# A change to a kernel

A Trainium2 kernel in raw Bass. Each change is traced through the code before it is run; then its result is given, and at the end why.

## The inputs

From the reference program:

~~~python
kernel_name = 'mk_cond_resid_d4_seqx_r4_45e015'
~~~

The reference program's inputs, by name, type and shape:

~~~text
x: float32 [2, 1024, 256]
cond_1024: float32 [2, 256]
L0_cond_W_q: float32 [256, 256]
L0_cond_b_q: float32 [256]
L0_cond_W_kv: float32 [256, 512]
L0_cond_b_kv: float32 [512]
L0_cond_no_op_k: float32 [1, 16, 1, 16]
L0_cond_no_op_v: float32 [1, 16, 1, 16]
L0_cond_W_proj: float32 [256, 256]
L0_cond_b_proj: float32 [256]
L1_cond_router_w: float32 [8, 256]
L1_cond_router_t_w: float32 [8, 256]
L1_cond_router_bias: float32 [8]
L1_cond_sw1: float32 [512, 256]
L1_cond_sw3: float32 [512, 256]
L1_cond_sw2: float32 [256, 512]
L1_cond_rw1: float32 [8, 128, 256]
L1_cond_rw2: float32 [8, 256, 128]
L2_cond_weight_matrix: float32 [512, 256]
L2_cond_W_proj: float32 [256, 256]
L2_cond_b_proj: float32 [256]
L3_cond_Wx: float32 [256, 1024]
L3_cond_Wh: float32 [256, 1024]
L3_cond_b: float32 [1024]
~~~

## The kernel

This version passes the check below. Parts that the changes do not touch are left out, as marked.

~~~python
from contextlib import ExitStack
import concourse.bass as bass
from concourse import mybir
F32 = mybir.dt.float32
ALU = mybir.AluOpType
ACT = mybir.ActivationFunctionType
AX = mybir.AxisListType
P = 128
B, T, D = 2, 1024, 256
C = D // P
HEADS = 16
HS = 512
MS = HS // P
E = 8
G4 = 4 * D
TOP_K = 2
EPS = 1e-9
CT = 256
CHUNKS = T // CT
NT = B * CT
Q = NT // P
# ... lines 22 to 34 stand in the diff
    for name, width in (("cond", C * B), ("b_q", C), ("b_kv", 2 * C), ("no_k", C), ("no_v", C),
                        ("b_proj", C), ("b_proj2", C), ("router", C * E), ("router_t", C * E),
                        ("router_bias", E), ("head", C * HEADS), ("before", E * E), ("ident", 16)):
        SMALL[name] = (at, at + width)
# ... lines 39 to 46 stand in the diff
            return ctx.enter_context(nc.sbuf_tensor(name, shape, F32))
        def sem(name):
            return ctx.enter_context(nc.semaphore(name))
        xz_dram = nc.dram_tensor("xz_scratch", (B, T, G4), F32).ap()
        comb_dram = nc.dram_tensor("comb_scratch", (CHUNKS, NT * E), F32).ap()
        small_sb = sb("small_sb", [P, N_SMALL])
# ... lines 53 to 63 stand in the diff
        wx_sb = sb("wx_sb", [P, C, G4])
        wh_sb = sb("wh_sb", [P, C, G4])
# ... lines 66 to 78 left out
        before = part("before", "p (e f) -> p e f", e=E)
        ident = part("ident")
        stream = sb("stream", [P, C, B, T])
# ... lines 82 to 94 left out
        x1 = sb("x1", [P, C, NT])
        x2 = sb("x2", [P, C, NT])
        x3 = sb("x3", [P, C, NT])
# ... lines 98 to 102 left out
        s_top = sb("s_top", [P, Q, E])
        top = sb("top", [P, Q, E])
        den = sb("den", [P, Q])
        den_eps = sb("den_eps", [P, Q])
        den_inv = sb("den_inv", [P, Q])
        den_ok = sb("den_ok", [P, Q])
        inv_ok = sb("inv_ok", [P, Q])
        half_bad = sb("half_bad", [P, Q])
        comb_a = sb("comb_a", [P, Q, E])
        comb_b = sb("comb_b", [P, Q, E])
        comb = sb("comb", [P, Q, E])
# ... lines 114 to 123 stand in the diff
        bank = [ctx.enter_context(nc.psum_tensor(f"bank{n}", [P, 512], F32)) for n in range(8)]
        t_if_b = bank[3][:, 0:3 * HC].rearrange("p (g c r) -> p g c r", g=3, r=32)
        t_c_b = bank[4][:, 0:HC].rearrange("p (c r) -> p c r", r=32)
        cell_b = bank[5][:, 0:4 * C * B].rearrange("p (v q k) -> p v q k", v=2, k=2)
        g_pairs = bank[6][:, 0:4 * C * B].rearrange("p (v q k) -> p v q k", v=2, k=2)
# ... lines 129 to 136 stand in the diff
        heads_made = sem("heads_made")
        u_made = sem("u_made")
# ... lines 139 to 141 left out
        rep_made = sem("rep_made")
        d_made = sem("d_made")
# ... lines 144 to 149 stand in the diff
        comb_out = sem("comb_out")
        comb_stored = sem("comb_stored")
        comb_in = sem("comb_in")
        up_made = sem("up_made")
        sig_out = sem("sig_out")
        gated_out = sem("gated_out")
        shared_out = sem("shared_out")
        hid_made = sem("hid_made")
        gelu_out = sem("gelu_out")
        expert_out = sem("expert_out")
        moe_made = sem("moe_made")
        x2_out = sem("x2_out")
        lin_made = sem("lin_made")
        x3_out = sem("x3_out")
        x3_kept = sem("x3_kept")
        xz_made = sem("xz_made")
        xz_out = sem("xz_out")
        xz_stored = [sem(f"xz_stored{q}") for q in range(Q)]
# ... lines 168 to 170 left out
        t_if = sem("t_if")
        t_c = sem("t_c")
        t_o = sem("t_o")
# ... lines 174 to 177 left out
        cell = sem("cell")
        cell_tanh = sem("cell_tanh")
        hid = sem("hid")
        staged_clear = sem("staged_clear")
# ... lines 182 to 252 stand in the diff
            act.dma_start(wu_sb[:], wu).then_inc(w_in["wu"], 16)
            act.dma_start(stream[:, :, :, :], x).then_inc(x_in, 16)
            act.wait_ge(small_in, 16)
            act.wait_ge(u_made, 1)
            for m in range(C):
                nc.scalar.activation(u_act[:, m, :], bank[4][:, m * B:(m + 1) * B], ACT.Gelu,
                                     bias=b_proj2[:, m:m + 1]).then_inc(u_out, 1)
            act.wait_ge(setup_out, 5)
            with act.Fori(0, CHUNKS) as i:
                act.wait_ge(d_made, i + 1)
                for b in range(B):
                    nc.scalar.activation(w1[:, b, :], bank[0][0:HEADS, b * CT:(b + 1) * CT], ACT.Sigmoid,
                                         bias=score_b[:, b:b + 1]).then_inc(w1_out, 1)
# ... lines 266 to 295 stand in the diff
                return ap.unsqueeze(2).to_broadcast([P, C, B])
# ... lines 297 to 300 left out
            nc.vector.tensor_tensor(kv[:, :, :], bank[0][:, 0:2 * C * B].rearrange("p (m b) -> p m b", b=B),
                                    b_kv.unsqueeze(2).to_broadcast([P, 2 * C, B]), ALU.add).then_inc(kv_out, 1)
# ... lines 303 to 307 left out
            for dst, src in ((k_heads, k_diff), (v_heads, v_diff)):
                for m in range(C):
                    nc.vector.tensor_tensor(dst[:, m, :, :],
                                            head[:, m, :].unsqueeze(1).to_broadcast([P, B, HEADS]),
                                            src[:, m, :].unsqueeze(2).to_broadcast([P, B, HEADS]),
                                            ALU.mult).then_inc(heads_made, 1)
# ... lines 314 to 318 left out
            nc.vector.tensor_tensor(attn_b[:, :], bank[2][:, 8:8 + C], b_proj, ALU.add).then_inc(setup_out, 1)
# ... lines 320 to 324 left out
                                  bank[5][:, 0:C * B]).then_inc(setup_out, 1)
# ... lines 326 to 331 stand in the diff
                        out=x1[:, c, :].rearrange("p (b t) -> p b t", b=B),
                        in0=bank[1 + c][:, :].rearrange("p (b t) -> p b t", b=B), scalar=attn_b[:, c:c + 1],
                        in1=stream[:, c, :, bass.ds(i * CT, CT)], op0=ALU.add, op1=ALU.add).then_inc(x1_out, 1)
                steps = 11
                done = [0]
                def step(ins):
                    done[0] += 1
                    ins.then_inc(top_step, 1)
                    dve.wait_ge(top_step, i * steps + done[0])
                rivals = sel[:, :, :].unsqueeze(2).to_broadcast([P, Q, E, E])
                own = sel[:, :, :].unsqueeze(3).to_broadcast([P, Q, E, E])
# ... lines 343 to 350 left out
                step(nc.vector.tensor_reduce(rank[:, :, :], beats[:, :, :, :], AX.X, ALU.add))
                nc.vector.tensor_scalar(top[:, :, :], rank[:, :, :], float(TOP_K), None, ALU.is_lt)
                step(nc.vector.scalar_tensor_tensor(out=s_top[:, :, :], in0=rank[:, :, :], scalar=float(TOP_K),
                                                    in1=s_all[:, :, :], op0=ALU.is_lt, op1=ALU.mult))
                step(nc.vector.tensor_reduce(den[:, :], s_top[:, :, :], AX.X, ALU.add))
                nc.vector.tensor_scalar(den_ok[:, :], den[:, :], EPS, None, ALU.is_gt)
                step(nc.vector.tensor_scalar(den_eps[:, :], den[:, :], EPS, None, ALU.add))
                nc.vector.tensor_scalar(half_bad[:, :], den_ok[:, :], -1.0 / TOP_K, 1.0 / TOP_K, ALU.mult, ALU.add)
                step(nc.vector.reciprocal(den_inv[:, :], den_eps[:, :]))
                nc.vector.tensor_tensor(comb_b[:, :, :], top[:, :, :],
                                        half_bad[:, :].unsqueeze(2).to_broadcast([P, Q, E]), ALU.mult)
# ... lines 362 to 415 stand in the diff
                    dve.wait_ge(z_c, now)
                    nc.vector.transpose(bank[4][:, 0:HC], bank[1][:, 0:HC]).then_inc(t_c, 1)
                    dve.wait_ge(a_if, now)
                    dve.wait_ge(cell, now)
                    nc.vector.tensor_tensor(if_act[:, par, 0, :, 1], if_act[:, par, 1, :, 0],
                                            cell_b[:, 1 - par, :, 1], ALU.mult).then_inc(kept, 1)
                    dve.wait_ge(z_o, now)
                    nc.vector.transpose(bank[3][:, 2 * HC:3 * HC], bank[2][:, 0:HC]).then_inc(t_o, 1)
                    dve.wait_ge(a_c, now)
                    dve.wait_ge(kept, now)
                    nc.vector.tensor_tensor_scan(cell_b[:, par, :, :].rearrange("p q k -> p (q k)"),
                                                 g_pairs[:, par, :, :].rearrange("p q k -> p (q k)"),
                                                 if_act[:, par, 0, :, :].rearrange("p q k -> p (q k)"), 0.0,
                                                 ALU.mult, ALU.add).then_inc(cell, 1)
                    dve.wait_ge(cell_tanh, now)
                    dve.wait_ge(a_o, now)
                    if u == 0:
# ... lines 433 to 438 stand in the diff
            pe.wait_ge(w_in["wproj2"], 16)
            for m in range(C):
                for c in range(C):
                    last = nc.tensor.matmul(bank[4][:, m * B:(m + 1) * B], wproj2_sb[:, c, m * P:(m + 1) * P],
                                            cond[:, c, :], start=(c == 0), stop=(c == C - 1))
            last.then_inc(u_made, 1)
            pe.wait_ge(w_in["wkv"], 16)
            for m in range(2 * C):
                for c in range(C):
                    last = nc.tensor.matmul(bank[0][:, m * B:(m + 1) * B], wkv_sb[:, c, m * P:(m + 1) * P],
                                            cond[:, c, :], start=(c == 0), stop=(c == C - 1))
            last.then_inc(kv_made, 1)
            pe.wait_ge(w_in["wq"], 16)
            pe.wait_ge(heads_made, 2 * C)
            for c in range(C):
                for m in range(C):
                    last = nc.tensor.matmul(bank[1][:, c * B * HEADS:(c + 1) * B * HEADS],
# ... lines 456 to 458 left out
            last.then_inc(setup_made, 1)
# ... lines 460 to 463 left out
            pe.wait_ge(w_in["wproj"], 16)
            for c in range(C):
                for m in range(C):
                    last = nc.tensor.matmul(bank[2][:, 8 + c:9 + c], wproj_sb[:, m, c * P:(c + 1) * P],
                                            no_v[:, m:m + 1], start=(m == 0), stop=(m == C - 1))
            last.then_inc(setup_made, 1)
            for b in range(B):
                for m in range(C):
                    last = nc.tensor.matmul(bank[3][0:HEADS, b * D:(b + 1) * D], v_heads[:, m, b, :],
                                            wproj_sb[:, m, :], start=(m == 0), stop=(m == C - 1))
            last.then_inc(setup_made, 1)
            pe.wait_ge(w_in["wu"], 16)
            pe.wait_ge(u_out, C)
            for c in range(C):
                for m in range(C):
                    last = nc.tensor.matmul(bank[5][:, c * B:(c + 1) * B], wu_sb[:, m, c * P:(c + 1) * P],
                                            u_act[:, m, :], start=(m == 0), stop=(m == C - 1))
            last.then_inc(setup_made, 1)
# ... lines 482 to 484 left out
            with pe.Fori(0, CHUNKS) as i:
                for b in range(B):
                    for c in range(C):
                        last = nc.tensor.matmul(bank[0][0:HEADS, b * CT:(b + 1) * CT], score_w[:, c, b, :],
                                                stream[:, c, b, bass.ds(i * CT, CT)],
                                                start=(c == 0), stop=(c == C - 1))
                last.then_inc(d_made, 1)
                pe.wait_ge(w1_out, i * B + B)
                for c in range(C):
                    for b in range(B):
                        last = nc.tensor.matmul(bank[1 + c][:, b * CT:(b + 1) * CT],
                                                value_w[:, b, c * P:(c + 1) * P], w1[:, b, :],
                                                start=True, stop=True)
                    last.then_inc(attn_made, 1)
                pe.wait_ge(x1_out, i * C + C)
                for q in range(Q):
                    for c in range(C):
                        nc.tensor.matmul(bank[3][:, q * E:(q + 1) * E], x1[:, c, q * P:(q + 1) * P],
                                         router[:, c, :], start=(c == 0), stop=False)
                    for c in range(C):
# ... lines 505 to 571 stand in the diff
                        pe.wait_ge(staged_in[n], both)
                    for z, g0, g1, _, taken in groups:
                        pe.wait_ge(taken, now)
                        for j in range(J):
                            last = nc.tensor.matmul(
                                z[32 * j:32 * j + B, 0:(g1 - g0) * HC].rearrange("p (g m) -> p g m", m=HC),
                                ident[:, k:k + HU + 1:HU], staged_v[:, n, g0:g1, j, :],
# ... lines 579 to 584 stand in the diff
                            for j in range(J):
                                last = nc.tensor.matmul(
                                    z[32 * j:32 * j + B, 0:(g1 - g0) * HC].rearrange("p (g m) -> p g m", m=HC),
# ... lines 588 to 594 stand in the diff
    import concourse.bacc as bacc
    from concourse.bass_utils import run_bass_kernel_spmd
    a = {k: np.asarray(v) for k, v in inputs.items()}
    def fold_rows(w):
        n = w.shape[1]
        return w.reshape(4, 2, 32, n).transpose(0, 2, 1, 3).reshape(P, C, n)
    def fold_cols(w):
        n = w.shape[0]
        return w.reshape(n, 4, 2, 32).transpose(0, 2, 1, 3).reshape(n, D)
    def plain_rows(w):
        return w.reshape(-1, P, w.shape[1]).transpose(1, 0, 2)
# ... lines 606 to 609 left out
    before = (np.arange(E)[None, :] < np.arange(E)[:, None]).astype(f).reshape(1, E * E)
    parts = {
# ... lines 612 to 614 left out
        "no_k": vector(a["L0_cond_no_op_k"].reshape(-1)),
        "no_v": vector(a["L0_cond_no_op_v"].reshape(-1)),
        "b_proj": fold_rows(a["L0_cond_b_proj"].reshape(D, 1)),
        "b_proj2": vector(a["L2_cond_b_proj"]),
        "router": fold_rows(a["L1_cond_router_w"].T),
        "router_t": fold_rows(a["L1_cond_router_t_w"].T),
        "router_bias": np.broadcast_to(a["L1_cond_router_bias"][None, :], (P, E)),
        "head": plain_rows(heads),
# ... lines 623 to 639 stand in the diff
        "wx": fold_rows(a["L3_cond_Wx"]),
        "wh": fold_rows(a["L3_cond_Wh"]),
        "bias_z": np.broadcast_to(a["L3_cond_b"][None, :], (P, G4)),
# ... lines 643 to 645 left out
    for name in _INS:
        v = np.ascontiguousarray(arrays[name])
        feed[f"in_{name}"] = v
        args.append(nc.dram_tensor(f"in_{name}", v.shape, mybir.dt.from_np(v.dtype), kind="ExternalInput").ap())
    args.append(nc.dram_tensor("out_y", (P, C, B, T), F32, kind="ExternalOutput").ap())
# ... lines 651 to 655 left out
~~~

## The check

Each version is built for the chip and then run in the instruction-level simulator with its race detector on. The run must end, and the outputs must be finite and agree with the reference within bounds. A version can fail by a data race, a semaphore race, a deadlock, NaN or inf, wrong values, a read of memory that it has not written, or a refusal by the build. The simulator fills memory that was never written with NaN and refuses most reads of bytes that still belong to an earlier tile.

## Change 1, to the kernel above

~~~diff
--- before.py
+++ after.py
@@ -22,13 +22,24 @@
 HALVES = CT // P
 XZ_COLS = 512
 NXZ = Q * (G4 // XZ_COLS)
+Q_ORDER = tuple(range(0, Q, HALVES)) + tuple(q for q in range(Q) if q % HALVES)
+LIN_BANKS = (4, 7)
 U = 8
 ITERS = T // U
 HU = U // 2
 J = 4
 HC = D // J
 GI, GF, GO, GC = 0, 1, 2, 3
-STORES = 8
+CITERS = CT // U
+STORES = 2
+UPS = 2 * MS + E
+UNITS = MS + E
+OUTS = UNITS // 2
+JOBS = UPS + C * OUTS
+GATE_ITERS = 2
+REST_ITERS = CITERS - JOBS - GATE_ITERS
+DOWN = 2 * UPS
+assert HU == Q and C == 2 and REST_ITERS > 0
 SMALL = {}
 def _pack_small():
     at = 0
@@ -39,8 +50,7 @@
         at += width
     return at
 N_SMALL = _pack_small()
-def cond_stack_kernel(nc, x, small, wkv, wq, wproj, sw1, sw3, sw2, rw1, rw2, wu, we, wproj2, wx, wh,
-                      bias_z, y):
+def cond_stack_kernel(nc, x, small, wkv, wq, wproj, moe, wu, we, wproj2, wx, wh, bias_z, y):
     ctx = ExitStack()
     with ctx:
         def sb(name, shape):
@@ -53,11 +63,7 @@
         wkv_sb = sb("wkv_sb", [P, C, 2 * D])
         wq_sb = sb("wq_sb", [P, C, D])
         wproj_sb = sb("wproj_sb", [P, C, D])
-        sw1_sb = sb("sw1_sb", [P, C, HS])
-        sw3_sb = sb("sw3_sb", [P, C, HS])
-        sw2_sb = sb("sw2_sb", [P, MS, D])
-        rw1_sb = sb("rw1_sb", [P, E, C, P])
-        rw2_sb = sb("rw2_sb", [P, E, D])
+        moe_sb = sb("moe_sb", [P, 2 * JOBS, P])
         wu_sb = sb("wu_sb", [P, C, D])
         we_sb = sb("we_sb", [P, C, D])
         wproj2_sb = sb("wproj2_sb", [P, C, D])
@@ -114,10 +120,11 @@
         comb_all = sb("comb_all", [P, NT, E])
         sig = sb("sig", [P, 2, NT])
         gated = sb("gated", [P, 2, NT])
-        shared = sb("shared", [P, MS, NT])
-        expert = sb("expert", [P, E, NT])
+        gate_in = sb("gate_in", [P, NT])
+        hidden = sb("hidden", [P, UNITS, NT])
         xz_sb = sb("xz_sb", [P, Q, G4])
         staged = sb("staged", [P, 2, 4, D])
+        blocks = sb("blocks", [P, 2, P])
         h_ring = sb("h_ring", [P, U, C, B])
         if_act = sb("if_act", [P, 2, 2, C * B, 2])
         o_act = sb("o_act", [P, 2, C * B])
@@ -129,8 +136,8 @@
         c_tanh = bank[6][:, 4 * C * B:6 * C * B].rearrange("p (v q) -> p v q", v=2)
         small_in = sem("small_in")
         x_in = sem("x_in")
-        w_in = {n: sem(f"{n}_in") for n in ("wkv", "wq", "wproj", "sw1", "sw3", "sw2", "rw1", "rw2", "wu",
-                                            "we", "wproj2", "wx", "wh", "bias_z")}
+        w_in = {n: sem(f"{n}_in") for n in ("wkv", "wq", "wproj", "up", "down", "wu", "we", "wproj2",
+                                            "wx", "wh", "bias_z")}
         kv_made = sem("kv_made")
         kv_out = sem("kv_out")
         diff_made = sem("diff_made")
@@ -144,6 +151,7 @@
         w1_out = sem("w1_out")
         attn_made = sem("attn_made")
         x1_out = sem("x1_out")
+        x1_kept = sem("x1_kept")
         route_made = sem("route_made")
         s_out = sem("s_out")
         top_step = sem("top_step")
@@ -182,71 +190,134 @@
         staged_in = [sem(f"staged_in{n}") for n in range(2)]
         staged_used = [sem(f"staged_used{n}") for n in range(2)]
         added = sem("added")
+        block_in = [sem(f"block_in{n}") for n in range(2)]
+        block_used = [sem(f"block_used{n}") for n in range(2)]
+        job_taken = sem("job_taken")
+        side_sig = sem("side_sig")
+        side_gated = sem("side_gated")
+        side_gelu = sem("side_gelu")
         y_stored = sem("y_stored")
         block = ctx.enter_context(nc.Block())
         @block.sync
         def _(sp):
             sp.dma_start(small_sb[:, :], small).then_inc(small_in, 16)
             for name, dst, src in (("wkv", wkv_sb, wkv), ("wq", wq_sb, wq), ("wproj", wproj_sb, wproj),
-                                   ("sw1", sw1_sb, sw1), ("sw3", sw3_sb, sw3), ("rw1", rw1_sb, rw1),
-                                   ("sw2", sw2_sb, sw2), ("rw2", rw2_sb, rw2), ("we", we_sb, we),
+                                   ("up", moe_sb[:, 0:DOWN, :], moe[:, 0:DOWN, :]),
+                                   ("down", moe_sb[:, DOWN:, :], moe[:, DOWN:, :]), ("we", we_sb, we),
                                    ("wx", wx_sb, wx), ("bias_z", bias_z_sb, bias_z), ("wh", wh_sb, wh)):
                 sp.dma_start(dst[:], src).then_inc(w_in[name], 16)
             with sp.Fori(0, CHUNKS) as i:
                 sp.wait_ge(comb_out, i + 1)
                 sp.dma_start(comb_dram[bass.ds(i, 1), :].rearrange("a (q p e) -> p (a q) e", q=Q, e=E),
                              comb[:, :, :]).then_inc(comb_stored, 16)
-                sp.wait_ge(comb_stored, i * 16 + 16)
+            sp.wait_ge(comb_stored, 16 * (CHUNKS + 1))
+            def spread(m):
                 sp.dma_start(comb_all[:, :, :].rearrange("p n e -> p (n e)"),
-                             comb_dram[bass.ds(i, 1), :].partition_broadcast(P).rearrange("p a n -> p (a n)")
+                             comb_dram[bass.ds(m, 1), :].partition_broadcast(P).rearrange("p a n -> p (a n)")
                              ).then_inc(comb_in, 16)
+            def gate_inputs(m):
+                rows = [sp.snap(m * CT + half * P) for half in range(HALVES)]
+                tiles = [sp.snap(m * NXZ + 2 * (at + 1)) for at in range(Q)]
+                stored = sp.snap(m * 16 + 32)
+                for at, q in enumerate(Q_ORDER):
+                    b, half = q // HALVES, q % HALVES
+                    sp.wait_ge(xz_out, tiles[at])
+                    if half == 0:
+                        for n in range(2):
+                            sp.dma_start(staged[b * HU:(b + 1) * HU, n, :, :].rearrange("p g d -> p (g d)"),
+                                         xz_sb[n * HU:(n + 1) * HU, q, :]).then_inc(staged_in[n], 16)
+                    sp.dma_start(xz_dram[b, bass.ds(rows[half], P), :],
+                                 xz_sb[:, q, :]).then_inc(xz_stored[q], 16)
                 for q in range(Q):
-                    b, half = q // HALVES, q % HALVES
-                    sp.wait_ge(xz_out, i * NXZ + 2 * (q + 1))
-                    sp.dma_start(xz_dram[b, bass.ds(i * CT + half * P, P), :],
-                                 xz_sb[:, q, :]).then_inc(xz_stored[q], 16)
-            def stage(step, n):
+                    sp.wait_ge(xz_stored[q], stored)
+            def stage(used, n, at):
+                sp.wait_ge(staged_used[n], used)
                 for b in range(B):
                     sp.dma_start(staged[b * HU:(b + 1) * HU, n, :, :].rearrange("p g d -> p (g d)"),
-                                 xz_dram[b, bass.ds(step, HU), :]).then_inc(staged_in[n], 16)
-            for q in range(Q):
-                sp.wait_ge(xz_stored[q], 16 * (CHUNKS + 1))
+                                 xz_dram[b, bass.ds(at, HU), :]).then_inc(staged_in[n], 16)
+            def bring(used, n, block_):
+                sp.wait_ge(block_used[n], used)
+                sp.dma_start(blocks[:, n, :], moe_sb[:, bass.ds(block_, 1), :].rearrange("p a n -> p (a n)")
+                             ).then_inc(block_in[n], 16)
+            def rounds(i, first, length, job=None):
+                with sp.Fori(0, length) as k:
+                    at = [sp.snap(i * CT + k * U + (first * U + U + n * HU)) for n in range(2)]
+                    used = sp.snap(i * CITERS + k + (first + 1))
+                    if job is not None:
+                        jobs = sp.snap(i * JOBS + k + (job + 1))
+                        block_ = [sp.snap(k * 2 + (2 * job + n)) for n in range(2)]
+                    for n in range(2):
+                        stage(used, n, at[n])
+                        if job is not None:
+                            bring(jobs, n, block_[n])
+            per_store = CITERS // STORES
+            def store(i, piece):
+                at, count = sp.snap(i * CT + piece * per_store * U), sp.snap(
+                    i * CITERS + ((piece + 1) * per_store + 1))
+                sp.wait_ge(added, count)
+                sp.dma_start(y[:, :, :, bass.ds(at, per_store * U)],
+                             stream[:, :, :, bass.ds(at, per_store * U)]).then_inc(y_stored, 16)
+            spread(0)
+            sp.wait_ge(w_in["up"], 16)
+            for n in range(2):
+                bring(1, n, n)
             sp.wait_ge(staged_clear, 1)
-            for n in range(2):
-                stage(n * HU, n)
-            per_store = ITERS // STORES
-            def store(at, first):
-                sp.wait_ge(added, first + 1)
-                sp.dma_start(y[:, :, :, bass.ds(at, T // STORES)],
-                             stream[:, :, :, bass.ds(at, T // STORES)]).then_inc(y_stored, 16)
-            with sp.Fori(0, STORES - 1) as o:
-                with sp.Fori(0, per_store) as k:
-                    for n in range(2):
-                        sp.wait_ge(staged_used[n], o * per_store + k + 1)
-                        stage((o * per_store + k + 1) * U + n * HU, n)
-                store(o * (T // STORES), (o + 1) * per_store)
-            with sp.Fori(0, per_store - 1) as k:
+            gate_inputs(0)
+            with sp.Fori(0, CHUNKS - 1) as i:
+                chunk_ = sp.snap(i + 1)
+                sp.wait_ge(w_in["down"], 16)
+                sp.wait_ge(expert_out, i * E + E)
+                spread(chunk_)
+                assert per_store == UPS
+                rounds(i, 0, UPS, 1)
+                store(i, 0)
+                rounds(i, UPS, GATE_ITERS)
+                rounds(i, UPS + GATE_ITERS, C * OUTS - 1, UPS + 1)
+                jobs = sp.snap(i * JOBS + (JOBS + 1))
                 for n in range(2):
-                    sp.wait_ge(staged_used[n], k + (STORES - 1) * per_store + 1)
-                    stage((k + (STORES - 1) * per_store + 1) * U + n * HU, n)
-            store((STORES - 1) * (T // STORES), ITERS)
-            sp.wait_ge(y_stored, 16 * STORES)
+                    bring(jobs, n, n)
+                rounds(i, CITERS - REST_ITERS - 1, REST_ITERS)
+                store(i, 1)
+                used = sp.snap(i * CITERS + CITERS)
+                for n in range(2):
+                    sp.wait_ge(staged_used[n], used)
+                gate_inputs(i + 1)
+            for piece in range(STORES):
+                rounds(CHUNKS - 1, piece * per_store, per_store - piece)
+                store(CHUNKS - 1, piece)
+            sp.wait_ge(y_stored, 16 * STORES * CHUNKS)
         @block.gpsimd
         def _(pool):
             pool.sem_inc(x3_kept, 1)
             for q in range(Q):
                 pool.sem_inc(xz_stored[q], 16)
             pool.sem_inc(added, 1)
+            pool.sem_inc(comb_stored, 16)
+            pool.sem_inc(x1_kept, 1)
+            for n in range(2):
+                pool.sem_inc(block_used[n], 1)
+            pool.sem_inc(job_taken, 1)
             pool.memset(staged[:, :, :, :], 0.0).then_inc(staged_clear, 1)
             with pool.Fori(0, CHUNKS) as i:
-                pool.wait_ge(x3_out, i * (C * B) + C * B)
+                pool.wait_ge(x1_out, i * C + C)
                 pool.tensor_copy(stream[:, :, :, bass.ds(i * CT, CT)],
+                                 x1[:, :, :].rearrange("p c (b t) -> p c b t", b=B)).then_inc(x1_kept, 1)
+            def keep(m):
+                pool.wait_ge(x3_out, m * (C * B) + C * B)
+                pool.tensor_copy(stream[:, :, :, bass.ds(m * CT, CT)],
                                  x3[:, :, :].rearrange("p c (b t) -> p c b t", b=B)).then_inc(x3_kept, 1)
-            with pool.Fori(0, ITERS) as i:
-                pool.wait_ge(hid, i * U + U + 1)
-                out = stream[:, :, :, bass.ds(i * U, U)].rearrange("p c b t -> p (c b) t")
+            def add(it):
+                pool.wait_ge(hid, it * U + U + 1)
+                out = stream[:, :, :, bass.ds(it * U, U)].rearrange("p c b t -> p (c b) t")
                 pool.tensor_tensor(out, out, h_ring[:, :, :, :].rearrange("p u c b -> p (c b) u"),
                                    ALU.add).then_inc(added, 1)
+            keep(0)
+            with pool.Fori(0, CHUNKS - 1) as i:
+                with pool.Fori(0, CITERS) as k:
+                    add(i * CITERS + k)
+                keep(i + 1)
+            with pool.Fori(0, CITERS) as k:
+                add(k + (CHUNKS - 1) * CITERS)
         @block.scalar
         def _(act):
             act.dma_start(wproj2_sb[:], wproj2).then_inc(w_in["wproj2"], 16)
@@ -266,30 +337,51 @@
                 act.wait_ge(route_made, i + 1)
                 nc.scalar.activation(s_all[:, :, :].rearrange("p q e -> p (q e)"), bank[3][:, 0:Q * E],
                                      ACT.Sigmoid).then_inc(s_out, 1)
-                for m in range(MS):
-                    act.wait_ge(up_made, i * MS + m + 1)
-                    if m >= 2:
-                        act.wait_ge(gated_out, i * MS + m - 1)
-                    nc.scalar.activation(sig[:, m % 2, :], bank[4 + 2 * (m % 2)][:, :],
-                                         ACT.Sigmoid).then_inc(sig_out, 1)
-                for e in range(E):
-                    act.wait_ge(hid_made, i * E + e + 1)
-                    nc.scalar.activation(expert[:, e, :], bank[e % 4][:, :], ACT.Gelu).then_inc(gelu_out, 1)
-            act.preload_act_table_set("sigmoid_and_others")
-            with act.Fori(0, ITERS) as i:
-                count = [act.snap(i * U + u + 1) for u in range(U + 1)]
+            for m in range(MS):
+                act.wait_ge(up_made, m + 1)
+                if m >= 2:
+                    act.wait_ge(gated_out, m - 1)
+                nc.scalar.activation(sig[:, m % 2, :], bank[4 + 2 * (m % 2)][:, :],
+                                     ACT.Sigmoid).then_inc(sig_out, 1)
+            for e in range(E):
+                act.wait_ge(hid_made, e + 1)
+                nc.scalar.activation(hidden[:, MS + e, :], bank[e % 4][:, :], ACT.Gelu).then_inc(gelu_out, 1)
+            def steps(it, side=None):
+                begun = [act.snap(it * U + u + 2) for u in range(U)]
                 for u in range(U):
-                    par = u % 2
-                    act.wait_ge(t_if, count[u + 1])
+                    if side and u in side:
+                        side[u]()
+                    par, now = u % 2, begun[u]
+                    act.wait_ge(t_if, now)
                     nc.scalar.activation(if_act[:, par, :, :, 0], t_if_b[:, 0:2, :, 0:B],
                                          ACT.Sigmoid).then_inc(a_if, 1)
-                    act.wait_ge(t_c, count[u + 1])
+                    act.wait_ge(t_c, now)
                     nc.scalar.activation(g_pairs[:, par, :, 1], t_c_b[:, :, 0:B], ACT.Tanh).then_inc(a_c, 1)
-                    act.wait_ge(t_o, count[u + 1])
+                    act.wait_ge(t_o, now)
                     nc.scalar.activation(o_act[:, par, :], t_if_b[:, 2, :, 0:B], ACT.Sigmoid).then_inc(a_o, 1)
-                    act.wait_ge(cell, count[u + 1])
+                    act.wait_ge(cell, now)
                     nc.scalar.activation(c_tanh[:, par, :], cell_b[:, par, :, 1],
                                          ACT.Tanh).then_inc(cell_tanh, 1)
+            act.preload_act_table_set("sigmoid_and_others")
+            with act.Fori(0, CHUNKS - 1) as i:
+                with act.Fori(0, MS) as m:
+                    def side_sigmoid():
+                        act.wait_ge(job_taken, i * UPS + m * 2 + 2)
+                        nc.scalar.activation(sig[:, 0, :], gate_in[:, :], ACT.Sigmoid).then_inc(side_sig, 1)
+                    steps(i * CITERS + m * 2)
+                    steps(i * CITERS + m * 2 + 1, {0: side_sigmoid})
+                with act.Fori(0, E) as k:
+                    steps(i * CITERS + k + 2 * MS)
+                def side_gelus():
+                    act.wait_ge(job_taken, i * UPS + UPS + 1)
+                    nc.scalar.activation(hidden[:, MS:UNITS, :], hidden[:, MS:UNITS, :],
+                                         ACT.Gelu).then_inc(side_gelu, 1)
+                    act.preload_act_table_set("sigmoid_and_others")
+                steps(i * CITERS + UPS, {0: side_gelus})
+                with act.Fori(0, CITERS - UPS - 1) as k:
+                    steps(i * CITERS + k + (UPS + 1))
+            with act.Fori(0, CITERS) as k:
+                steps(k + (CHUNKS - 1) * CITERS)
         @block.vector
         def _(dve):
             def pairs(ap):
@@ -326,6 +418,7 @@
             dve.wait_ge(setup_out, 5)
             dve.wait_ge(x_in, 16)
             with dve.Fori(0, CHUNKS) as i:
+                dve.wait_ge(x1_kept, i + 1)
                 for c in range(C):
                     dve.wait_ge(attn_made, i * C + c + 1)
                     nc.vector.scalar_tensor_tensor(
@@ -362,54 +455,67 @@
                 step(nc.vector.tensor_tensor(inv_ok[:, :], den_inv[:, :], den_ok[:, :], ALU.mult))
                 step(nc.vector.tensor_tensor(comb_a[:, :, :], s_top[:, :, :],
                                              inv_ok[:, :].unsqueeze(2).to_broadcast([P, Q, E]), ALU.mult))
+                dve.wait_ge(comb_stored, i * 16 + 16)
                 nc.vector.tensor_tensor(comb[:, :, :], comb_a[:, :, :], comb_b[:, :, :],
                                         ALU.add).then_inc(comb_out, 1)
                 assert done[0] == steps
-                for m in range(MS):
-                    pair = 4 + 2 * (m % 2)
-                    dve.wait_ge(sig_out, i * MS + m + 1)
-                    nc.vector.tensor_tensor(gated[:, m % 2, :], sig[:, m % 2, :], bank[pair][:, :],
-                                            ALU.mult).then_inc(gated_out, 1)
-                    dve.wait_ge(gated_out, i * MS + m + 1)
-                    nc.vector.tensor_tensor(shared[:, m, :], gated[:, m % 2, :], bank[pair + 1][:, :],
-                                            ALU.mult).then_inc(shared_out, 1)
-                dve.wait_ge(comb_in, i * 16 + 16)
-                for e in range(E):
-                    dve.wait_ge(gelu_out, i * E + e + 1)
-                    nc.vector.tensor_tensor(expert[:, e, :], expert[:, e, :], comb_all[:, :, e],
-                                            ALU.mult).then_inc(expert_out, 1)
+            for m in range(MS):
+                pair = 4 + 2 * (m % 2)
+                dve.wait_ge(sig_out, m + 1)
+                nc.vector.tensor_tensor(gated[:, m % 2, :], sig[:, m % 2, :], bank[pair][:, :],
+                                        ALU.mult).then_inc(gated_out, 1)
+                dve.wait_ge(gated_out, m + 1)
+                nc.vector.tensor_tensor(hidden[:, m, :], gated[:, m % 2, :], bank[pair + 1][:, :],
+                                        ALU.mult).then_inc(shared_out, 1)
+            def scale(e):
+                nc.vector.tensor_tensor(hidden[:, MS + e, :], hidden[:, MS + e, :], comb_all[:, :, e],
+                                        ALU.mult).then_inc(expert_out, 1)
+            def layer2(m, c, src):
+                nc.vector.scalar_tensor_tensor(out=x2[:, c, :].rearrange("p (b t) -> p b t", b=B),
+                                               in0=src[:, :].rearrange("p (b t) -> p b t", b=B),
+                                               scalar=1.0 / (1 + TOP_K),
+                                               in1=stream[:, c, :, bass.ds(m * CT, CT)], op0=ALU.mult,
+                                               op1=ALU.add).then_inc(x2_out, 1)
+            def finish(m):
+                dve.wait_ge(x3_kept, m + 1)
                 for c in range(C):
-                    dve.wait_ge(moe_made, i * C + c + 1)
-                    nc.vector.scalar_tensor_tensor(out=x2[:, c, :], in0=bank[4 + c][:, :],
-                                                   scalar=1.0 / (1 + TOP_K), in1=x1[:, c, :], op0=ALU.mult,
-                                                   op1=ALU.add).then_inc(x2_out, 1)
-                dve.wait_ge(x3_kept, i + 1)
-                for c in range(C):
-                    dve.wait_ge(lin_made, i * C + c + 1)
+                    dve.wait_ge(lin_made, m * C + c + 1)
                     for b in range(B):
                         cols = slice(b * CT, (b + 1) * CT)
-                        nc.vector.scalar_tensor_tensor(out=x3[:, c, cols], in0=bank[6 + c][:, cols],
+                        nc.vector.scalar_tensor_tensor(out=x3[:, c, cols], in0=bank[LIN_BANKS[c]][:, cols],
                                                        scalar=cond_out[:, c, b:b + 1], in1=x2[:, c, cols],
                                                        op0=ALU.add, op1=ALU.add).then_inc(x3_out, 1)
                 for n in range(NXZ):
-                    q, g = n // 2, n % 2
+                    q, g = Q_ORDER[n // 2], n % 2
                     cols = slice(g * XZ_COLS, (g + 1) * XZ_COLS)
                     if g == 0:
-                        dve.wait_ge(xz_stored[q], i * 16 + 16)
-                    dve.wait_ge(xz_made, i * NXZ + n + 1)
+                        dve.wait_ge(xz_stored[q], m * 16 + 16)
+                    dve.wait_ge(xz_made, m * NXZ + n + 1)
                     nc.vector.tensor_tensor(xz_sb[:, q, cols], bank[n % 4][:, :], bias_z_sb[:, cols],
                                             ALU.add).then_inc(xz_out, 1)
-            dve.wait_ge(xz_out, CHUNKS * NXZ)
+            dve.wait_ge(comb_in, 16)
+            for e in range(E):
+                dve.wait_ge(gelu_out, e + 1)
+                scale(e)
+            dve.wait_ge(x1_kept, CHUNKS + 1)
+            for c in range(C):
+                dve.wait_ge(moe_made, c + 1)
+                layer2(0, c, bank[4 + c])
+            dve.wait_ge(w_in["bias_z"], 16)
+            finish(0)
+            dve.wait_ge(xz_out, NXZ)
             nc.vector.memset(bank[0][:, :], 0.0).then_inc(t_if, 1)
             nc.vector.memset(bank[1][:, :], 0.0).then_inc(t_c, 1)
             nc.vector.memset(bank[2][:, :], 0.0).then_inc(t_o, 1)
             nc.vector.memset(bank[6][:, 0:6 * C * B], 0.0)
             nc.vector.memset(bank[5][:, 0:4 * C * B], 0.0).then_inc(cell, 1)
             nc.vector.tensor_copy(h_ring[:, U - 1, :, :], cond).then_inc(hid, 1)
-            with dve.Fori(0, ITERS) as i:
-                added_count = dve.snap(i + 1)
-                count = [dve.snap(i * U + u + 1) for u in range(U)]
+            def steps(it, side=None):
+                added_count = dve.snap(it + 1)
+                count = [dve.snap(it * U + u + 1) for u in range(U)]
                 for u in range(U):
+                    if side and u in side:
+                        side[u]()
                     par, now = u % 2, count[u]
                     dve.wait_ge(z_if, now)
                     nc.vector.transpose(bank[3][:, 0:2 * HC], bank[0][:, 0:2 * HC]).then_inc(t_if, 1)
@@ -433,6 +539,52 @@
                         dve.wait_ge(added, added_count)
                     nc.vector.tensor_tensor(h_ring[:, u, :, :].rearrange("p c b -> p (c b)"), o_act[:, par, :],
                                             c_tanh[:, par, :], ALU.mult).then_inc(hid, 1)
+            def job_made(i, k):
+                dve.wait_ge(block_used[1], i * JOBS + k + 2)
+            with dve.Fori(0, CHUNKS - 1) as i:
+                with dve.Fori(0, MS) as m:
+                    def take_gate():
+                        job_made(i, m * 2)
+                        nc.vector.tensor_copy(gate_in[:, :], bank[7][:, :]).then_inc(job_taken, 1)
+                    def side_gate():
+                        dve.wait_ge(side_sig, i * MS + m + 1)
+                        nc.vector.tensor_tensor(gated[:, 0, :], sig[:, 0, :], gate_in[:, :],
+                                                ALU.mult).then_inc(side_gated, 1)
+                    def take_shared():
+                        job_made(i, m * 2 + 1)
+                        dve.wait_ge(side_gated, i * MS + m + 1)
+                        nc.vector.tensor_tensor(hidden[:, bass.ds(m, 1), :].rearrange("p a n -> p (a n)"),
+                                                gated[:, 0, :], bank[7][:, :], ALU.mult).then_inc(job_taken, 1)
+                    steps(i * CITERS + m * 2, {U - 1: take_gate})
+                    steps(i * CITERS + m * 2 + 1, {2: side_gate, U - 1: take_shared})
+                with dve.Fori(0, E) as e:
+                    def take_expert():
+                        job_made(i, e + 2 * MS)
+                        nc.vector.tensor_copy(hidden[:, bass.ds(e + MS, 1), :].rearrange("p a n -> p (a n)"),
+                                              bank[7][:, :]).then_inc(job_taken, 1)
+                    steps(i * CITERS + e + 2 * MS, {U - 1: take_expert})
+                def side_scale(e):
+                    def run():
+                        if e == 0:
+                            dve.wait_ge(side_gelu, i + 1)
+                            dve.wait_ge(comb_in, i * 16 + 32)
+                        scale(e)
+                    return run
+                steps(i * CITERS + UPS, {e + 1: side_scale(e) for e in range(U - 1)})
+                steps(i * CITERS + UPS + 1, {e + 1 - U: side_scale(e) for e in range(U - 1, E)})
+                for c in range(C):
+                    def take_out():
+                        job_made(i, UPS + c * OUTS + OUTS - 1)
+                        layer2(i + 1, c, bank[7])
+                    first = UPS + GATE_ITERS + c * OUTS
+                    with dve.Fori(0, OUTS - 1) as k:
+                        steps(i * CITERS + k + first)
+                    steps(i * CITERS + first + OUTS - 1, {U - 1: take_out})
+                with dve.Fori(0, REST_ITERS) as k:
+                    steps(i * CITERS + k + (CITERS - REST_ITERS))
+                finish(i + 1)
+            with dve.Fori(0, CITERS) as k:
+                steps(k + (CHUNKS - 1) * CITERS)
         @block.tensor
         def _(pe):
             pe.wait_ge(small_in, 16)
@@ -505,67 +657,64 @@
                         last = nc.tensor.matmul(bank[3][:, q * E:(q + 1) * E], cond_rep[:, c, q // HALVES, :],
                                                 router_t[:, c, :], start=False, stop=(c == C - 1))
                 last.then_inc(route_made, 1)
-                pe.wait_ge(w_in["sw1"], 16)
-                pe.wait_ge(w_in["sw3"], 16)
-                for m in range(MS):
-                    pair = 4 + 2 * (m % 2)
-                    if m >= 2:
-                        pe.wait_ge(shared_out, i * MS + m - 1)
-                    for w, k in ((sw1_sb, pair), (sw3_sb, pair + 1)):
-                        for c in range(C):
-                            last = nc.tensor.matmul(bank[k][:, :], w[:, c, m * P:(m + 1) * P], x1[:, c, :],
-                                                    start=(c == 0), stop=(c == C - 1))
-                    last.then_inc(up_made, 1)
-                pe.wait_ge(w_in["rw1"], 16)
                 pe.wait_ge(s_out, i + 1)
-                for e in range(E):
-                    if e >= 4:
-                        pe.wait_ge(gelu_out, i * E + e - 3)
+            pe.wait_ge(w_in["up"], 16)
+            pe.wait_ge(x1_kept, CHUNKS + 1)
+            for m in range(MS):
+                pair = 4 + 2 * (m % 2)
+                if m >= 2:
+                    pe.wait_ge(shared_out, m - 1)
+                for w in range(2):
                     for c in range(C):
-                        last = nc.tensor.matmul(bank[e % 4][:, :], rw1_sb[:, e, c, :], x1[:, c, :],
+                        last = nc.tensor.matmul(bank[pair + w][:, :].rearrange("p (b t) -> p b t", b=B),
+                                                moe_sb[:, 2 * (2 * m + w) + c, :], stream[:, c, :, 0:CT],
                                                 start=(c == 0), stop=(c == C - 1))
-                    last.then_inc(hid_made, 1)
-                pe.wait_ge(w_in["sw2"], 16)
-                pe.wait_ge(w_in["rw2"], 16)
-                pe.wait_ge(shared_out, i * MS + MS)
+                last.then_inc(up_made, 1)
+            for e in range(E):
+                if e >= 4:
+                    pe.wait_ge(gelu_out, e - 3)
                 for c in range(C):
-                    cols = slice(c * P, (c + 1) * P)
-                    for m in range(MS):
-                        nc.tensor.matmul(bank[4 + c][:, :], sw2_sb[:, m, cols], shared[:, m, :],
-                                         start=(m == 0), stop=False)
-                    for e in range(E):
-                        if c == 0:
-                            pe.wait_ge(expert_out, i * E + e + 1)
-                        last = nc.tensor.matmul(bank[4 + c][:, :], rw2_sb[:, e, cols], expert[:, e, :],
-                                                start=False, stop=(e == E - 1))
-                    last.then_inc(moe_made, 1)
-                pe.wait_ge(w_in["we"], 16)
-                pe.wait_ge(x2_out, i * C + C)
+                    last = nc.tensor.matmul(bank[e % 4][:, :].rearrange("p (b t) -> p b t", b=B),
+                                            moe_sb[:, 2 * (2 * MS + e) + c, :], stream[:, c, :, 0:CT],
+                                            start=(c == 0), stop=(c == C - 1))
+                last.then_inc(hid_made, 1)
+            pe.wait_ge(w_in["down"], 16)
+            pe.wait_ge(shared_out, MS)
+            for c in range(C):
+                for k in range(UNITS):
+                    if c == 0 and k >= MS:
+                        pe.wait_ge(expert_out, k - MS + 1)
+                    last = nc.tensor.matmul(bank[4 + c][:, :], moe_sb[:, DOWN + c * UNITS + k, :],
+                                            hidden[:, k, :], start=(k == 0), stop=(k == UNITS - 1))
+                last.then_inc(moe_made, 1)
+            def finish(m):
+                pe.wait_ge(x2_out, m * C + C)
                 for c in range(C):
                     for k in range(C):
-                        last = nc.tensor.matmul(bank[6 + c][:, :], we_sb[:, k, c * P:(c + 1) * P], x2[:, k, :],
-                                                start=(k == 0), stop=(k == C - 1))
+                        last = nc.tensor.matmul(bank[LIN_BANKS[c]][:, :], we_sb[:, k, c * P:(c + 1) * P],
+                                                x2[:, k, :], start=(k == 0), stop=(k == C - 1))
                     last.then_inc(lin_made, 1)
-                pe.wait_ge(w_in["wx"], 16)
-                pe.wait_ge(x3_out, i * (C * B) + C * B)
+                pe.wait_ge(x3_out, m * (C * B) + C * B)
                 for n in range(NXZ):
-                    q, g = n // 2, n % 2
+                    q, g = Q_ORDER[n // 2], n % 2
                     if n >= 4:
-                        pe.wait_ge(xz_out, i * NXZ + n - 3)
+                        pe.wait_ge(xz_out, m * NXZ + n - 3)
                     for c in range(C):
                         last = nc.tensor.matmul(bank[n % 4][:, :], x3[:, c, q * P:(q + 1) * P],
                                                 wx_sb[:, c, g * XZ_COLS:(g + 1) * XZ_COLS],
                                                 start=(c == 0), stop=(c == C - 1))
                     last.then_inc(xz_made, 1)
-                pe.wait_ge(xz_out, i * NXZ + NXZ)
+            pe.wait_ge(w_in["we"], 16)
+            pe.wait_ge(w_in["wx"], 16)
+            finish(0)
             wh_v = wh_sb[:, :, :].rearrange("p c (g j m) -> p c g j m", g=4, j=J)
             staged_v = staged[:, :, :, :].rearrange("p n g (j m) -> p n g j m", j=J)
             groups = ((bank[0], GI, GF + 1, z_if, t_if), (bank[1], GC, GC + 1, z_c, t_c),
                       (bank[2], GO, GO + 1, z_o, t_o))
             pe.wait_ge(w_in["wh"], 16)
-            with pe.Fori(0, ITERS) as i:
-                count = [pe.snap(i * U + u + 1) for u in range(U)]
-                both = pe.snap(i * (16 * B) + 16 * B)
+            def steps(it, side=None):
+                count = [pe.snap(it * U + u + 1) for u in range(U)]
+                both = pe.snap(it * (16 * B) + 16 * B)
                 for u in range(U):
                     now, prev, n, k = count[u], (u - 1) % U, u // HU, u % HU
                     if k == 0:
@@ -579,6 +728,8 @@
                                 start=True, stop=False, skip_group_check=True)
                     if k == HU - 1:
                         last.then_inc(staged_used[n], 1)
+                    if side:
+                        side(u)
                     pe.wait_ge(hid, now)
                     for z, g0, g1, made, _ in groups:
                         for c in range(C):
@@ -588,7 +739,48 @@
                                     h_ring[:, prev, c, :], wh_v[:, c, g0:g1, j, :],
                                     start=False, stop=(c == C - 1), skip_group_check=True)
                         last.then_inc(made, 1)
-_INS = ("x", "small", "wkv", "wq", "wproj", "sw1", "sw3", "sw2", "rw1", "rw2", "wu", "we", "wproj2", "wx",
+            def job(count, u, rhs, start=False, stop=False, free=None):
+                n, tile = u // Q, u % Q
+                if tile == 0:
+                    pe.wait_ge(block_in[n], count * 16 + 16)
+                if u == 0 and free:
+                    free()
+                last = nc.tensor.matmul(bank[7][:, tile * P:(tile + 1) * P], blocks[:, n, :], rhs(n, tile),
+                                        start=start and n == 0, stop=stop and n == 1, skip_group_check=True)
+                if tile == Q - 1:
+                    last.then_inc(block_used[n], 1)
+            with pe.Fori(0, CHUNKS - 1) as i:
+                with pe.Fori(0, UPS) as k:
+                    def tokens(n, tile):
+                        return stream[:, n, tile // HALVES,
+                                      bass.ds(i * CT + (CT + tile % HALVES * P), P)]
+                    def taken():
+                        pe.wait_ge(job_taken, i * UPS + k + 1)
+                    steps(i * CITERS + k, lambda u: job(i * JOBS + k, u, tokens, True, True, taken))
+                with pe.Fori(0, GATE_ITERS) as k:
+                    steps(i * CITERS + k + UPS)
+                with pe.Fori(0, C) as c:
+                    def out(r, start, stop, free=None):
+                        def units(n, tile):
+                            return hidden[:, bass.ds(r * 2 + n, 1), tile * P:(tile + 1) * P
+                                          ].rearrange("p a n -> p (a n)")
+                        steps(i * CITERS + c * OUTS + r + (UPS + GATE_ITERS),
+                              lambda u: job(i * JOBS + c * OUTS + r + UPS, u, units, start, stop, free))
+                    def ready():
+                        pe.wait_ge(expert_out, i * E + 2 * E)
+                        pe.wait_ge(x2_out, i * C + c + C)
+                    out(0, True, False, ready)
+                    with pe.Fori(1, OUTS - 1) as r:
+                        out(r, False, False)
+                    out(OUTS - 1, False, True)
+                with pe.Fori(0, REST_ITERS) as k:
+                    steps(i * CITERS + k + (CITERS - REST_ITERS))
+                pe.wait_ge(hid, i * CT + CT + 1)
+                finish(i + 1)
+                pe.wait_ge(xz_out, i * NXZ + 2 * NXZ)
+            with pe.Fori(0, CITERS) as k:
+                steps(k + (CHUNKS - 1) * CITERS)
+_INS = ("x", "small", "wkv", "wq", "wproj", "moe", "wu", "we", "wproj2", "wx",
         "wh", "bias_z")
 def kernel(**inputs):
     import numpy as np
@@ -623,17 +815,23 @@
         "before": np.broadcast_to(before, (P, E * E)),
         "ident": np.eye(P, 16, dtype=f),
     }
+    ups = []
+    for m in range(MS):
+        for name in ("L1_cond_sw1", "L1_cond_sw3"):
+            ups.append(fold_rows(a[name][m * P:(m + 1) * P].T))
+    for e in range(E):
+        ups.append(fold_rows(a["L1_cond_rw1"].reshape(E, P, D)[e].T))
+    down = [plain_rows(fold_cols(a["L1_cond_sw2"].T))]
+    down += [fold_cols(w.T)[:, None, :] for w in a["L1_cond_rw2"]]
+    down = np.concatenate(down, axis=1)
+    downs = [down[:, :, c * P:(c + 1) * P] for c in range(C)]
     arrays = {
         "x": a["x"].reshape(B, T, 4, 2, 32).transpose(2, 4, 3, 0, 1).reshape(P, C, B, T),
         "small": np.concatenate([parts[n].reshape(P, -1) for n in SMALL], axis=1),
         "wkv": fold_rows(a["L0_cond_W_kv"]),
         "wq": plain_rows(fold_cols(a["L0_cond_W_q"].T)),
         "wproj": plain_rows(fold_cols(a["L0_cond_W_proj"])),
-        "sw1": fold_rows(a["L1_cond_sw1"].T),
-        "sw3": fold_rows(a["L1_cond_sw3"].T),
-        "sw2": plain_rows(fold_cols(a["L1_cond_sw2"].T)),
-        "rw1": a["L1_cond_rw1"].reshape(E, P, 4, 2, 32).transpose(2, 4, 0, 3, 1).reshape(P, E, C, P),
-        "rw2": np.stack([fold_cols(w.T) for w in a["L1_cond_rw2"]], axis=1),
+        "moe": np.concatenate(ups + downs, axis=1),
         "wu": plain_rows(fold_cols(a["L2_cond_weight_matrix"][:D])),
         "we": fold_rows(fold_cols(a["L2_cond_weight_matrix"][D:])),
         "wproj2": fold_rows(a["L2_cond_W_proj"]),
~~~

### Trace

1. The diff, hunk by hunk:
- Constants: CITERS=32, STORES=2, UPS=16, UNITS=12, OUTS=6, JOBS=28, GATE_ITERS=2, REST_ITERS=2, DOWN=32, `Q_ORDER`=(0,2,1,3), `LIN_BANKS`=(4,7).
- Buffers: five MoE weight tiles become `moe_sb`. `shared` and `expert` become `hidden`. `gate_in` and `blocks` are new.
- Semaphores: `x1_kept`, `block_in`, `block_used`, `job_taken`, `side_sig`, `side_gated`, `side_gelu`.
- SP: `comb` stores, `spread`, `gate_inputs`, `stage`, `bring`, `rounds`, `store`.
- Pool: x1 goes to `stream`, then `keep` and `add` per chunk.
- ACT and DVE: routing loop for all chunks, MoE of chunk 0 up front, then side work inside `steps`.
- PE: same split, with `job` writing bank 7 between recurrence matmuls.
- Host: `moe` packing.

2. Space. Removed weights: 1024+1024+1024+2048+2048 = 7168 floats. `moe_sb` is 56·128 = 7168. `hidden` is 6144, equal to the old 2048+4096. Growth is `gate_in` 512 plus `blocks` 256 floats, 3 KiB per partition. The printed large tiles come to about 165 KiB, below the roughly 208 KiB usable.

3. `comb` before its store. Pool gives `comb_stored` 16. DVE waits `i * 16 + 16` before writing `comb`. For i=0 that is Pool's 16, for i=1 it is 32, the first DMA complete. SP then waits for 80 = 16·5 before any `spread`. Each DMA is issued only after the previous one has landed, so no mixed count meets a wait.

4. x1 and `stream`. DVE waits `x1_kept` at i+1 and Pool copies after `x1_out`, so x1 is not overwritten early. Can Pool overwrite x under a reader? The score matmuls and the DVE add of chunk i both precede `x1_out`. PE waits for `x1_kept` 5 before reading `stream` as x1. `s_all` of chunk i+1 follows `route_made`, hence `x1_out` of i+1, which DVE issues after the top-k of chunk i.

5. Staging. `gate_inputs` fills iteration 0 of each chunk from q=0 and q=2: two DMAs of 16 per n, and PE waits `it*32+32`. `rounds` bring iterations 1..16, 17..18, 19..29 and 30..31. In the last chunk the lengths are 16 and 15, again 31. `stage` waits `staged_used` at i·32+k+1 for the first range, which is the previous iteration's reader. `xz_stored` is waited at m·16+32, so DRAM reads follow all rows landing. The direct reads of `xz_sb` finish before PE passes `staged_in`, and DVE's next `finish` is behind that.

6. Weight blocks. Initial `block_used`=1. Job 1 waits 2, job 16 waits 17, and job 17 (block 34) waits 18. Job 27 uses blocks 54 and 55, the last of 56. The next chunk's job 0 waits i·28+29. PE waits `block_in` at count·16+16, with one DMA per job and n. No deadlock: job 16 is brought before `store(i, 0)`, and iteration 16 is staged too.

7. Stores. `store(i,0)` waits `added` at i·32+17 and `store(i,1)` at i·32+33, with initial 1. Eight stores add 128, matching `16 * STORES * CHUNKS`. Pool's `keep(i+1)` follows `x3_out`, after the PE and DVE reads of x1 in that chunk.

8. Handover of bank 7. Job k waits `job_taken` at i·16+k+1: for k=0 it is Pool's 1, for k=1 it is 2 after `take_gate`, and for i=1, k=0 it is 17. DVE reads after `block_used[1]` at i·28+k+2, whose increment sits on the last tile's matmul. For output columns, c=0 waits `expert_out` i·8+16 and c=1 waits `x2_out` i·2+3, after `layer2` of c=0. Access order is closed.

9. ACT and DVE side work. `side_sigmoid` waits `job_taken` i·16+2m+2, after the gate copy. `side_gate` waits `side_sig`. The gelus wait i·16+17, all sixteen jobs. `scale` waits `side_gelu` and `comb_in` i·16+32. At u=7 DVE waits for a job whose matmul PE issues before `pe.wait_ge(hid, now)`, so no cycle appears.

10. `finish(i+1)` writes banks 0..4 and 7 between chunks. PE first waits `hid` at i·256+257, after every step of the chunk. The cell state lies in bank 5, and `finish` leaves banks 5 and 6 alone. Extra transposed lanes are finite leftovers that nothing uses.

11. What values does bank 7 accumulate? The order in `job` is `n, tile = u // Q, u % Q`, so u=0..3 is n=0, tiles 0..3, and u=4..7 is n=1, tiles 0..3. The flag is `start=start and n == 0`. For the up jobs start is True, so all four matmuls at u=0,1,2,3 have start set, each on 128 columns of the same 2 KiB bank and on all 128 partitions.

12. Written bits, first job. The Trainium skill's PSUM page states that a first matmul clears the bits of the whole bank across the quadrants it writes, leaving data in place, and that a later matmul without the flag overwrites where the bit is clear.
- u=0: columns 0..127 written, bits set.
- u=1: all bits cleared, then 128..255 set.
- u=2: cleared, 256..383 set.
- u=3: cleared, only 384..511 set.
- u=4: n=1, tile 0, start False. The bits of 0..127 are clear, so the n=0 partial sum is overwritten.
- u=5 and u=6 do the same to tiles 1 and 2.
- u=7: bits set, so tile 3 adds correctly.

13. Does another line save the sum? `skip_group_check=True` changes no flag. The matmuls between go to banks 0..2. There is no zero memset, and the four starts remain. The prologue starts each 512-column group with one matmul over all its columns, so chunk 0 is right. A middle job such as k=8 (the first expert) repeats the loss, as does k=15.

14. Output jobs. At r=0 four starts occur again, so unit 0 is lost on tiles 0..2. From u=4 onward bits are set, so r=1..5 accumulate normally. The inputs are already wrong: three quarters of the tokens in chunks 1..3 have gates, ups and expert hiddens made from half of the D contraction. `layer2` adds this to x2, and it passes through x3 and the LSTM input to y.

15. Weighing. Ordering, counters and space close. The lost partial sums occur on every schedule, stay finite and raise no fault on their own. The forecast is finite wrong values in chunks 1 to 3; the remaining doubt is whether the MoE term is large enough against the check's bounds.

Verdict before the run: it gives wrong values (chance of passing: 8 in 100).

### Result

The version failed with a data race.

~~~text
RaceCondition: Single-core race (core 0)
READ(stream) without proper synchronization with prior op WRITE(stream) which is Pool instruction #10, but this READ is only synchronized with Pool instructions through #9.
Prior Instruction I-542 :  PL TensorCopy wait:S[x3_out]>=4 out=[dt.float32@stream_set:[[4096, 128], [1024, 4], [1, 256]]] in=[dt.float32@x3_set:[[1024, 128], [1, 1024]]]  update:S[x3_kept]++1
Current Instruction I-562 :  PL TensorTensor out=[dt.float32@stream_set:R[Pool_tmp_565][[4096, 128], [1024, 4], [1, 8]]] in=[dt.float32@stream_set:R[Pool_tmp_565][[4096, 128], [1024, 4], [1, 8]], dt.float32@h_ring_set:[[32, 128], [1, 4], [4, 8]]] op=AluOpType.add  update:S[added]++1
~~~

## Trying a fix

The READ(stream) is Pool's TensorTensor in `add` (I-562). It touches bytes that Pool's TensorCopy in `keep(0)` (I-542, Pool instruction #10) wrote, while the waits behind it reach only #9. `add` waits for `hid` alone. DVE's only wait on `x3_kept` before those steps is `m + 1` in `finish(m)`; for m=0 Pool's initial `sem_inc` meets it, so it never covers the copy. The change put `keep(m)` directly before its chunk's adds without a wait on its completion. A repair needs Pool to wait for `m + 2`: initial 1 plus m+1 copies. Inside `keep`, one line covers `keep(0)` and `keep(i + 1)`. The x1 copies are covered through `x1_kept`. Separately, the lost sums of steps 11 to 14 remain; `start` at u=0 only cures them.

~~~diff
--- before.py
+++ after.py
@@ -307,4 +307,5 @@
                 pool.tensor_copy(stream[:, :, :, bass.ds(m * CT, CT)],
                                  x3[:, :, :].rearrange("p c (b t) -> p c b t", b=B)).then_inc(x3_kept, 1)
+                pool.wait_ge(x3_kept, m + 2)
             def add(it):
                 pool.wait_ge(hid, it * U + U + 1)
@@ -747,5 +748,5 @@
                     free()
                 last = nc.tensor.matmul(bank[7][:, tile * P:(tile + 1) * P], blocks[:, n, :], rhs(n, tile),
-                                        start=start and n == 0, stop=stop and n == 1, skip_group_check=True)
+                                        start=start and u == 0, stop=stop and n == 1, skip_group_check=True)
                 if tile == Q - 1:
                     last.then_inc(block_used[n], 1)
~~~

Pool passes `x3_kept` at 2, 3, 4 and 5 only after each copy has landed, and the next copy follows the wait, so neither a cycle nor an ambiguous count arises. With one start at u=0, the bank's bits are cleared once, tiles 1 to 3 overwrite, and u=4 to 7 add. No space is added. The risk is another race later in the long chunk loop, or a left-out line, which this early stop hid. Chance of passing: 77 in 100.

The patched version passed the check.

The run confirms that the race is gone and that no later fault shows in the check; the patched version was not run on a chip. The new wait in `keep` asks for the copy's own increment, so it cures the race, and gives up only the issue of the first add before its copy has landed. The wait could also stand at the top of `add`. The `start` hunk was not run alone, so its need and effect rest on the written-bits rule.

## Why change 1 failed

The rule behind the message: a Pool access to bytes that an earlier Pool instruction wrote needs a wait or an explicit drain that covers that write, even within Pool. Before the change all copies ran first. DVE's `x3_kept` 2 wait, in chunk 1, put chunk 0's copy before `hid`; the last chunk's columns came 96 iterations later, behind DVE's `added` waits.

Chip harm from the race is unclear: both instructions cover 128 partitions, so each core rereads its own, while the skill's GPSIMD page describes stale reads of a different core's partitions.

The trace in hindsight. No step tested the pair. Step 7 came nearest: it wrote "Pool's `keep(i+1)` follows `x3_out`" and checked only who still reads x1. It never asked who next touches what `keep` writes. Step 15's "Ordering, counters and space close" is therefore false for the ordering: it rested on an unvisited edge, though `keep(0)` and the adds stand in the printed lines.

The bank 7 finding of steps 11 to 14 follows from the skill's PSUM page, and step 12 decides it. The race stopped the first run, so the wrong values were not shown by a run.

To carry over. When a change puts a Pool instruction behind an earlier Pool write of the same bytes, look for an explicit drain between them, or trace a wait before the later one back to the write's own increment, or to that of a Pool compute instruction issued after the write, as the `added` waits did before the change. Subtract the initial increment of that semaphore before believing a neighbour's wait covers it.
